# A change to a kernel

A Trainium2 kernel in raw Bass. Each change is traced through the code before it is run; then its result is given, and at the end why.

## The inputs

From the reference program:

~~~python
kernel_name = 'mk_adaln_d2_jaxref_r8_f9ac0c'
~~~

The reference program's inputs, by name, type and shape:

~~~text
L0_attn_J: float32 [4, 1024, 128]
L0_attn_W_Q: float32 [128, 128]
L0_attn_W_K: float32 [128, 128]
L0_attn_gamma: float32 [128]
L0_attn_beta: float32 [128]
L0_ffn_gate_w: float32 [8, 128]
L0_ffn_gate_b: float32 [8]
L0_ffn_w1: float32 [8, 128, 512]
L0_ffn_b1: float32 [8, 512]
L0_ffn_w2: float32 [8, 512, 128]
L0_ffn_b2: float32 [8, 128]
L0_c: float32 [4, 128]
L0_wmod: float32 [128, 768]
L1_attn_W_emb: float32 [2048, 128]
L1_attn_W_anchor: float32 [64, 64]
L1_attn_W_out: float32 [128, 1024]
L1_attn_b_out: float32 [128]
L1_ffn_w1_w: float32 [512, 128]
L1_ffn_w1_s: float32 [512]
L1_ffn_w2_w: float32 [512, 128]
L1_ffn_w2_s: float32 [512]
L1_ffn_h1_w: float32 [512, 512]
L1_ffn_h1_s: float32 [512]
L1_ffn_h2_w: float32 [512, 512]
L1_ffn_h2_s: float32 [512]
L1_ffn_w3_w: float32 [128, 512]
L1_ffn_w3_s: float32 [128]
L1_c: float32 [4, 128]
L1_wmod: float32 [128, 768]
~~~

## The kernel

This version passes the check below. Parts that the changes do not touch are left out, as marked.

~~~python
import itertools
from contextlib import ExitStack
import concourse.bass as bass
from concourse import mybir
ALU = mybir.AluOpType
ACT = mybir.ActivationFunctionType
F32 = mybir.dt.float32
F32R = mybir.dt.float32r
I32 = mybir.dt.int32
U32 = mybir.dt.uint32
X = mybir.AxisListType.X
B, N, D = 4, 1024, 128
T = N // 128
G, GT = 2, 4
GW = GT * 128
E, HC = 8, 4
H, DH, A = 16, 64, 64
AC = H * A // 128
# ... lines 19 to 24 left out
NT = WIDE + HALVES
# ... lines 26 to 33 left out
TINY = 2.938737e-39
# ... lines 35 to 44 left out
class Events:
    def __init__(self, sem, jobs, by=1):
        self.sem, self.jobs, self.by = sem, list(jobs), by
        self.at = {job: i for i, job in enumerate(self.jobs)}
        self.raised = 0
    def credit(self):
        return len(self.jobs) * self.by
    def now(self, job, b):
        return self.sem, ((b + 1) * len(self.jobs) + self.at[job] + 1) * self.by
    def before(self, job, b):
        return self.sem, (b * len(self.jobs) + self.at[job] + 1) * self.by
    def raise_(self, job):
        assert self.jobs[self.raised % len(self.jobs)] == job, (job, self.jobs[self.raised % len(self.jobs)])
        self.raised += 1
        return self.sem, self.by
class Spans(Events):
# ... lines 61 to 64 left out
    def now(self, s, b):
        return self.sem, sum(len(spans(i)) for i in range(b)) + s + 1
    def raise_(self, s):
        at = self.raised - len(spans(0))
        assert s == (at % G if at >= 0 else self.raised), (s, self.raised)
        self.raised += 1
        return self.sem, 1
class Once:
    def __init__(self, sem, jobs):
        self.sem, self.jobs = sem, list(jobs)
# ... lines 75 to 78 left out
    def raise_(self, job):
        assert self.jobs[self.raised] == job, (job, self.jobs[self.raised])
        self.raised += 1
        return self.sem, 1
def build(nc, ins, out):
    ctx = ExitStack()
    with ctx:
        def sb(name, shape, dt=F32):
            return ctx.enter_context(nc.sbuf_tensor(name, shape, dt))
        def sem(name):
            return ctx.enter_context(nc.semaphore(name))
# ... lines 90 to 96 left out
        anch = sb("anch", [128, 2, H * A], F32R)
# ... lines 98 to 101 left out
        ident = sb("ident", [128, 128])
# ... lines 103 to 105 left out
        ones = sb("ones", [128, 1])
# ... lines 107 to 150 left out
        sel = sb("sel", [128, T, E], F32R)
        tot = sb("tot", [128, E], F32R)
        tsum = sb("tsum", [128, E])
        gap = sb("gap", [128, T])
# ... lines 155 to 160 stand in the diff
        arena_at = nc.sbuf_base
        sb("arena", [128, 104 * 256])
        def at(name, kb, shape, dt=F32):
            return nc.alloc_sbuf_tensor_at(name, shape, dt, offset=arena_at + kb * 1024)
        hid = at("hid", 0, [128, 2, HC, 2, GW], F32R)
        hidc = at("hidc", 88, [128, 1, HC, 2, GW], F32R)
        attnT = at("attnT", 0, [128, AC, N])
        ring = at("ring", 32, [128, 4, GW])
# ... lines 169 to 175 left out
        a_raw = at("a_raw", 0, [128, H * A])
# ... lines 177 to 210 left out
        misc = at("misc", 60, [128, 2, GW])
        tmp = at("tmp", 64, [128, 2, GW])
        cmat = at("cmat", 68, [128, AC, 128])
        xb = at("xb", 72, [128, 2, T, 128])
        yb = at("yb", 80, [128, TOP_K, T, 128])
        ps = ctx.enter_context(nc.psum_tensor("ps", [128, 8, 512], F32))
# ... lines 217 to 220 left out
        gs2, ts, cs, bs, tiles_ = range(G), range(T), range(HC), range(B), range(NT)
        bgs = [(b, g) for b in bs for g in gs2]
# ... lines 223 to 273 left out
        out_stored = [[sem(f"out_stored{i}{g}") for g in gs2] for i in range(2)]
        gathered = [sem(f"gathered{s}") for s in spans(0)]
        pe_res = Events(sem("pe_res"), [("A", 0), ("h3T", 0), ("A", 1), ("h3T", 1), ("F", 0), ("F", 1)])
        pe_h2T = Spans(sem("pe_h2T"))
        pe_logits = Events(sem("pe_logits"), ts)
        pe_maxT = Events(sem("pe_maxT"), ts)
# ... lines 280 to 286 stand in the diff
            return [(g, part)] if part == "y" else [(g, part, c) for c in cs]
        ffn_order = [(0, "ab"), (0, "h1"), (1, "ab"), (0, "h2"), (1, "h1"), (0, "y"), (1, "h2"), (1, "y")]
        pe_ffn = Events(sem("pe_ffn"), [j for o in ffn_order for j in ffn_jobs(*o)])
        act_hi = Events(sem("act_hi"), [(g, c) for g in gs2 for c in cs])
        act_y0 = Spans(sem("act_y0"))
        act_hT = Spans(sem("act_hT"))
        act_maxT = Events(sem("act_maxT"), ts)
        act_exp = Events(sem("act_exp"), ts)
        act_attnT = Events(sem("act_attnT"), [(t, h) for t in ts for h in range(2)])
        act_zs = Events(sem("act_zs"), ["z"])
        act_y = Events(sem("act_y"), [("A", 0), ("A", 1), ("F", 0), ("F", 1)])
        act_h3T = Events(sem("act_h3T"), gs2)
        hidden_order = [o for o in ffn_order if o[1] != "y"]
        act_ffn = Events(sem("act_ffn"), [(g, p, c) for g, p in hidden_order for c in cs])
        var, norm, root = {}, {}, {}
        for k in ("L1a", "L1b"):
            for n, d in (("dve_var", var), ("dve_norm", norm), ("pool_rs", root)):
                ev = Events(sem(f"{n}_{k}"), gs2) if k == "L1b" else Spans(sem(f"{n}_{k}"))
# ... lines 305 to 307 left out
        dve_hT = Events(sem("dve_hT"), [("ffn", 0), ("ffn", 1)])
        dve_hTa = Spans(sem("dve_hTa"))
        dve_split = Events(sem("dve_split"), [(g, p, c) for g, p in hidden_order for c in cs])
        dve_res = Events(sem("dve_res"), [(p, g) for p in "AF" for g in gs2])
# ... lines 312 to 323 stand in the diff
        REST_PARTS = [(fab, 0), (fh1, 0), (fh1, 1024), (fh2, 0), (fh2, 1024), (fy, 0)]
        HT_BANKS = (6, 7, 0, 0)
        def hT_place(s, b):
            n = 128 * len(span(s, b))
# ... lines 328 to 331 left out
        set_free = {(0, "ab"): (pe_fin, ("O", 1)), (0, "h1"): (pe_fin, ("O", 1)),
# ... lines 333 to 358 left out
        def _(sp):
# ... lines 360 to 439 left out
            for j in range(NT + 2):
# ... lines 441 to 451 left out
                if j == LATE_LOADS:
                    load(w_emb[:, :], ins["w_emb"], l_emb)
                    load(w_oa[0:64, 0, 0:A], ins["w_anchor"], l_emb)
                    load(w_oa[64:128, :, :], ins["w_out"], l_emb)
            for b in bs:
                for g in gs2:
                    sp.wait_ge(*dve_res.now(("F", g), b))
                    load(by_tile(out[b])[:, g * GT:(g + 1) * GT, :], xb[:, b % 2, g * GT:(g + 1) * GT, :],
                         out_stored[b % 2][g])
            for i in range(2):
                for g in gs2:
                    sp.wait_ge(out_stored[i][g], 16 * B // 2)
        @block.gpsimd
        def _(pool):
            gp = nc.gpsimd
            gp.memset(ident[:, :], 0.0).then_inc(u_pool, 1)
            gp.memset(ones[:, :], 1.0).then_inc(u_pool, 1)
            gp.memset(ones_f[:, :], 1.0).then_inc(u_pool, 1)
            gp.memset(neghalf[:, :], -0.5).then_inc(u_pool, 1)
            gp.memset(oh_f[:, :], 0.0).then_inc(u_pool, 1)
            pool.wait_ge(u_pool, 5)
            gp.affine_select(out=ident[:, :], in_=ident[:, :], compare_op=ALU.not_equal, fill=1.0, base=0,
                             pattern=[[-1, 128]], channel_multiplier=1).then_inc(u_pool, 1)
            gp.affine_select(out=tri_f[:, :], in_=ones_f[:, :], compare_op=ALU.is_gt, fill=0.0, base=0,
                             pattern=[[1, 128]], channel_multiplier=-1).then_inc(u_pool, 1)
            for base in (0, -H):
                v = oh_f[:, :].rearrange("p (h a) -> p h a", h=H)
                gp.affine_select(out=v, in_=v, compare_op=ALU.not_equal, fill=1.0 if base else -1.0, base=base,
                                 pattern=[[-1, H], [0, A]], channel_multiplier=1).then_inc(u_pool, 1)
                pool.wait_ge(u_pool, 8 if base == 0 else 9)
            gp.memset(zeros[:, :, :], 0.0).then_inc(u_pool, 1)
            def rstd(k, b):
                pool.wait_ge(*dve_var[k].done(b))
                gp.tensor_tensor(rs[k][:, b, :], ve[k][:, :], neghalf[:, :], ALU.pow)\
                    .then_inc(*pool_rs[k].raise_(b))
            def scatter(b, part):
                pool.wait_ge(*act_h1.done((b, 1)))
                pool.wait_ge(*dve_pos.done(b))
                for t in part:
                    for k in range(TOP_K):
                        gp.indirect_dma_start(disp, bass.IndirectOffsetOnAxis(pos[:, b, k, t:t + 1].bitcast(U32), 0),
# ... lines 493 to 502 left out
            settled(gp.tensor_scalar(w_[:, 0:2, :], mj[:, 2], 0.0, 2.0, ALU.is_ge, ALU.mult))
            settled(gp.tensor_scalar(w_[:, 0:2, :], w_[:, 0:2, :], -1.0, None, ALU.add))
            settled(gp.tensor_tensor(w_[:, 2:4, :], w_[:, 0:2, :], mj[:, 2], ALU.mult))
            settled(gp.tensor_scalar(w_[:, 2:4, :], w_[:, 2:4, :], 0.25, None, ALU.max))
            settled(gp.tensor_tensor(mj[:, 2], w_[:, 0:2, :], w_[:, 2:4, :], ALU.mult))
            pool.wait_ge(l_ln, 32)
            settled(gp.tensor_tensor(r_[:, R_GG, :], mod[0:B, 0, 2, :], gb_rows[0:B, 0, :], ALU.mult))
            gp.tensor_tensor(r_[:, R_GBETA, :], mod[0:B, 0, 2, :], gb_rows[0:B, 1, :], ALU.mult).then_inc(pool_rows, 1)
# ... lines 511 to 515 left out
            gp.tensor_tensor(xa[:, 1], xa[:, 1], over_tiles(R_GBETA, 1, T), ALU.add).then_inc(pool_beta, 1)
# ... lines 517 to 519 left out
            for i in range(2):
                gp.tensor_tensor(parts[0][:, :, i, 1, :], raw[0][:, i], f(parts[0][:, :, i, 0, :]), ALU.subtract)\
# ... lines 522 to 526 left out
            def gather(b, places):
                for t, k in places:
# ... lines 529 to 531 left out
                    gp.indirect_dma_start(yb[:, k, t, :], None, ydisp,
                                          bass.IndirectOffsetOnAxis(ypos[:, b, k, t:t + 1].bitcast(U32), 0))\
                        .then_inc(gathered[s], 16)
            def rstd1(k, g, b):
                t_ = span_at(g, b) if k == "L1a" else slice(g * GT, (g + 1) * GT)
                pool.wait_ge(*var[k].now(g, b))
                gp.tensor_tensor(rs[k][:, 0, t_], ve[k][:, t_], neghalf[:, t_], ALU.pow).then_inc(*root[k].raise_(g))
            def modulate(s, b):
                pool.wait_ge(*norm["L1a"].now(s, b))
                h, n = hn[:, span_at(s, b), :], len(span(s, b))
                gp.tensor_tensor(h, h, over_tiles(R_C1A1, b, n), ALU.mult).then_inc(*pool_mul.raise_(s))
                pool.wait_ge(*pool_mul.now(s, b))
                gp.tensor_tensor(h, h, over_tiles(R_SA1, b, n), ALU.add).then_inc(*pool_h.raise_(s))
# ... lines 545 to 551 left out
            gather(0, places[0:8])
            prepared(0, 0)
            gather(0, places[8:10])
            prepared(1, 0)
# ... lines 556 to 562 stand in the diff
                if more:
# ... lines 564 to 575 stand in the diff
                        modulate(3, 0)
                    if more and t < T - 3:
                        gather(b + 1, places[2 * t:2 * t + 2])
                if more:
                    gather(b + 1, places[2 * (T - 3):])
                if more:
                    for g in gs2:
                        rstd1("L1a", g, b + 1)
                for g in gs2:
                    rstd1("L1b", g, b)
                if more:
                    pool.wait_ge(*dve_split.now((1, "ab", HC - 1), b))
                    for g in gs2:
                        modulate(g, b + 1)
        @block.scalar
        def _(act):
            sc = nc.scalar
            def copy(dst, src, scale=1.0):
                return sc.activation(dst, src, ACT.Copy, scale=scale)
            turns = itertools.cycle(range(4))
            def load_table(func):
                i = next(turns)
                sc.activation(unused[:, i:i + 1], ones[:, :], func)
            def from_psum(bank, dst, ev, job, func=ACT.Copy, n=GW, **kw):
                sc.activation(dst, ps[:, bank, 0:n], func, **kw).then_inc(*ev.raise_(job))
            def expert_hi(q):
# ... lines 602 to 604 left out
                copy(parts[q % 2][:, :, :, :, :].rearrange("p e w s n -> p w e s n")[:, :, :, 0, :], raw[q % 2][:, :, :, :])\
                    .then_inc(*w_hi.raise_(q))
            def normalize(k, src, dst, b, ev):
                act.wait_ge(*dve_nmr[k].done(b))
                for t in ts if b else range(GT, T):
                    last = sc.activation(dst[:, t, :], src[:, t, :], ACT.Identity, scale=rs[k][:, b, t:t + 1],
# ... lines 611 to 631 left out
            def gram_out(b):
# ... lines 633 to 635 left out
                copy(gs[:, :], ps[:, 1, 0:128]).then_inc(*act_gs.raise_(b))
# ... lines 637 to 649 left out
            def tanh(b):
# ... lines 651 to 653 left out
                sc.activation(th[:, :], gap[:, :], ACT.Tanh, scale=0.5).then_inc(*act_th.raise_(b))
            def raw_out(l):
                act.wait_ge(*pe_setup.done(f"raw{l}"))
                for j in range(2):
                    last = copy(mod[0:B, l, 3 * j:3 * j + 3, :].rearrange("p j d -> p (j d)"), ps[0:B, 2 + 2 * l + j, 0:384])
                last.then_inc(*act_raw.raise_(l))
            act.wait_ge(l_mod, 32)
            sc.activation(silu[:, :], silu[:, :], ACT.Silu).then_inc(u_silu, 1)
            act.wait_ge(u_pool, 5)
            load_table(ACT.Tanh)
            def first_half(b):
                for g in gs2:
                    h0T_out(b, g)
                for g in gs2:
# ... lines 668 to 679 left out
            for b in bs:
                zb_made(b)
                for g in gs2:
                    h1T_out(b, g)
                for g in gs2:
# ... lines 685 to 693 left out
            for i, (w, at_, n) in enumerate(L1_PARTS):
                copy(w[:, 0, :], ffn_raw[:, at_:at_ + n]).then_inc(*f_hi.raise_(i))
# ... lines 696 to 701 left out
            def gelu(j, c):
# ... lines 703 to 706 left out
                if c in ACT_HI:
                    if j >= 2:
                        act.wait_ge(*mp_s.done(j - 2))
                    sc.activation(ring[:, c, 0:n], ps[:, 2 + c, 0:n], ACT.Gelu, bias=bias)
                    from_psum(2 + c, hid[:, j % 2, c, 0, 0:n], ma_gelu, (j, c), ACT.Gelu, n, bias=bias)
                else:
                    from_psum(2 + c, ring[:, c, 0:n], ma_gelu, (j, c), ACT.Gelu, n, bias=bias)
# ... lines 714 to 731 left out
            def gates_scaled(b, s):
                act.wait_ge(*all_gathered(s, b))
                for t in span(s, b):
                    last = sc.activation(yb[:, 0, t, :], yb[:, 0, t, :], ACT.Copy, scale=wgt[:, b, 0, t:t + 1])
                last.then_inc(*act_y0.raise_(s))
            def hT_attn(b, s):
                bank, g, tok = hT_place(s, b)
                act.wait_ge(*pe_h2T.now(s, b))
                act.wait_ge(*pe_logits.before(T - 1, b))
                from_psum(bank, hTa[:, 0, g, tok], act_hT, s, n=128 * len(span(s, b)))
            def attnT_out(t, b):
                if t == 0:
# ... lines 744 to 751 stand in the diff
                    if c == 0:
                        act.wait_ge(*set_free[g, part][0].now(set_free[g, part][1], b))
                    act.wait_ge(*dve_prod.now((g, c), b))
                    copy(dst[:, c, 0, :], ring[:, 2 * (c % 2) + 1, :]).then_inc(*act_hi.raise_((g, c)))
                for c in cs:
                    act.wait_ge(*pe_ffn.now((g, "a" if part == "ab" else part, c), b))
                    if part == "ab":
                        if c >= 2:
                            act.wait_ge(*dve_prod.now((g, c - 2), b))
                        else:
                            act.wait_ge(*(dve_split.now((0, "h1", 2 * c), b) if g else pe_fin.now(("C", 3), b)))
                        sc.activation(ring[:, 2 * (c % 2), :], ps[:, ffn_bank(g, "a", c), :], ACT.Silu,
# ... lines 764 to 768 left out
                    else:
# ... lines 770 to 772 left out
                        if c in ACT_HI:
                            if c == 0 and (g, part) in set_free:
                                act.wait_ge(*set_free[g, part][0].now(set_free[g, part][1], b))
                            sc.activation(ring[:, c, :], ps[:, ffn_bank(g, part, c), :], ACT.Gelu, scale=fs[:, s:s + 1])
                            sc.activation(dst[:, c, 0, :], ps[:, ffn_bank(g, part, c), :], ACT.Gelu, scale=fs[:, s:s + 1])\
                                .then_inc(*act_ffn.raise_((g, part, c)))
                        else:
                            sc.activation(ring[:, c, :], ps[:, ffn_bank(g, part, c), :], ACT.Gelu, scale=fs[:, s:s + 1])\
# ... lines 781 to 783 left out
            def out_y(g, b):
                act.wait_ge(*pe_ffn.now((g, "y"), b))
                from_psum(ffn_bank(g, "y"), tmp[:, g, :], act_y, ("F", g), ACT.Copy, scale=col(GBS3, b))
            act.wait_ge(u_emb, 1)
            copy(a_raw[:, :], ps[:, 2:4, :].rearrange("p a n -> p (a n)"), scale=DH ** -0.5).then_inc(u_anch, 1)
            act.wait_ge(u_anch, 1)
            copy(anch[:, 0, :], a_raw[:, :]).then_inc(u_anch_hi, 1)
            load_table(ACT.Exp)
            act.wait_ge(u_emb, 2)
            copy(vout[:, 0:1024], ps[:, 4:6, :].rearrange("p a n -> p (a n)")).then_inc(u_vout, 1)
# ... lines 794 to 796 left out
            def maxT_out(t, b):
# ... lines 798 to 800 left out
                copy(mTs[:, :], ps[:, 1, 0:128]).then_inc(*act_maxT.raise_(t))
            maxT_out(0, 0)
            for b in bs:
                more = b + 1 < B
                for t in range(T + 2):
                    if b == 0 and t in (3, 5):
                        hT_attn(0, 2 + t // 5)
                    if 0 < t < T:
                        maxT_out(t, b)
                    if b == 0 and t == 1:
# ... lines 811 to 817 stand in the diff
                        attnT_out(t - 2, b)
                    if t < T:
# ... lines 820 to 826 stand in the diff
                        k0 = 2 + 2 * (t % 2)
                        sc.activation(ring[:, e0:e0 + 2, :], ps[:, k0:k0 + 2, :], ACT.Exp)\
                            .then_inc(*act_exp.raise_(t))
                    if b == 0 and t == 0:
# ... lines 831 to 833 left out
                if more:
                    for g in gs2:
                        gates_scaled(b + 1, g)
                for g in gs2:
                    act.wait_ge(*pe_fin.now(("O", g), b))
                    if g == 0:
                        act.wait_ge(*pe_res.before(("F", 1), b))
                    from_psum(2 + g, tmp[:, g, :], act_y, ("A", g), ACT.Identity, scale=col(GA1, b), bias=col(GABO, b))
# ... lines 842 to 848 stand in the diff
                def modulated():
                    act.wait_ge(*pe_res.now(("h3T", 1), b))
                    from_psum(0, misc[:, 1, :], act_h3T, 1, ACT.Identity, scale=col(C1B1, b), bias=col(SB1, b))
                hidden(0, "h1", b, modulated)
# ... lines 853 to 868 left out
        def _(dve):
# ... lines 870 to 873 left out
            def settle(own, ins_):
                chain = chains[own]
                chain[1] += 1
                ins_.then_inc(chain[0], 1)
                dve.wait_ge(chain[0], chain[1])
# ... lines 879 to 939 left out
            def centred(b):
# ... lines 941 to 944 left out
                v.scalar_tensor_tensor(pm[:, b % 2, :], ps[:, 1, 128:256], D ** -0.5, ident[:, :], ALU.mult, ALU.add)\
                    .then_inc(*dve_pm.raise_(b))
                dve.wait_ge(*dve_pm.done(b))
                settle(own, v.tensor_reduce(pmean[:, :], pm[:, b % 2, :], X, ALU.add))
# ... lines 949 to 956 left out
            def inner_stats(b):
                for g in gs2:
# ... lines 959 to 1013 left out
            SIZE, START, SHIFT, WIDE_AT, HALF_AT, PAST = 0, 1, 2, 3, 4, 5
            wide, half = slice(0, E), slice(E, 2 * E)
            def plan_tiles():
# ... lines 1017 to 1062 left out
                v.tensor_reduce(b2sel[:, :], ended[:, :, 0:E], X, ALU.add).then_inc(dve_meta, 1)
            def y_positions():
# ... lines 1065 to 1067 left out
                begin, step, from_, halves = mseg[:, WIDE_AT, wide], mseg[:, WIDE_AT, half], mseg[:, HALF_AT, wide], mseg[:, HALF_AT, half]
# ... lines 1069 to 1195 left out
            def split_expert(j, c):
# ... lines 1197 to 1201 left out
                if c in ACT_HI:
                    v.tensor_tensor(lo, ring[:, c, 0:n], f(hi), ALU.subtract).then_inc(*md_split.raise_((j, c)))
# ... lines 1204 to 1255 left out
            def residual(p, g, bank, b):
                x_ = xb[:, b % 2, g * GT:(g + 1) * GT, :]
                dve.wait_ge(*pe_res.now((p, g), b))
                v.tensor_tensor(x_, x_, ps[:, bank, :].rearrange("p (t d) -> p t d", t=GT), ALU.add)\
                    .then_inc(*dve_res.raise_((p, g)))
                if p == "A":
                    dve.wait_ge(*dve_res.now((p, g), b))
# ... lines 1263 to 1268 left out
            def hT_ffn(g, b):
# ... lines 1270 to 1272 left out
                split(b, hT[:, 0, g, :], hT[:, 1, g, :], misc[:, g, :], dve_hT, ("ffn", g))
            def neg_max(t, b):
                dve.wait_ge(*pe_logits.now(t, b))
# ... lines 1276 to 1280 left out
                settle(b, v.tensor_reduce(minus, ps[:, k0:k0 + 2, :].rearrange("p k (h a) -> p (k h) a", a=A), X, ALU.max,
                                          negate=True))
                settle(b, v.tensor_reduce(rounded, minus.unsqueeze(2), X, ALU.max, negate=True))
                both_ = f(m32[:, i, 0:4 * H]).rearrange("p (k h) -> p h k", k=2)[:, 0:H, :]
                v.tensor_reduce(f(m32[:, i, H:2 * H]), both_, X, ALU.add).then_inc(*dve_max.raise_(t))
            def exponentials(t):
                return ring[:, 2 * (t % 2):2 * (t % 2) + 2, :].rearrange("p k (h a) -> p (k h) a", a=A)
            def sums(t, b):
                dve.wait_ge(*act_exp.now(t, b))
                settle(b, v.tensor_reduce(lsum[:, :], exponentials(t), X, ALU.add))
                v.reciprocal(lrec[:, :], lsum[:, :]).then_inc(*dve_rec.raise_(t))
            def scaled(t, b):
                dve.wait_ge(*dve_rec.now(t, b))
                e = exponentials(t)
                to = e if t else misc[:, :, :].rearrange("p k (h a) -> p (k h) a", a=A)
                v.tensor_tensor(to, e, lrec[:, :].unsqueeze(2).broadcast_to([128, H, A]), ALU.mult)\
                    .then_inc(*dve_attn.raise_(t))
            def hidden(g, part, b, midway=None):
# ... lines 1299 to 1302 left out
                def remainder(c, slot):
                    v.tensor_tensor(dst[:, c, 1, :], ring[:, slot, :], f(dst[:, c, 0, :]), ALU.subtract)\
# ... lines 1305 to 1308 left out
                for c in cs:
                    dve.wait_ge(*act_ffn.now((g, part, c), b))
                    if part == "ab":
# ... lines 1312 to 1314 left out
                        elif g:
                            dve.wait_ge(*dve_split.now((0, "h1", 2 * c + 1), b))
                        slot = 2 * (c % 2) + 1
                        v.scalar_tensor_tensor(ring[:, slot, :], ps[:, ffn_bank(g, "b", c), :],
                                               fs[:, HC + c:HC + c + 1], ring[:, slot - 1, :], ALU.mult, ALU.mult)\
# ... lines 1320 to 1324 left out
                    else:
                        if c in ACT_HI:
                            remainder(c, c)
                        else:
                            split(b, dst[:, c, 0, :], dst[:, c, 1, :], ring[:, c, :], dve_split, (g, part, c))
# ... lines 1330 to 1332 left out
            v.tensor_reduce(rest[:, 0:1], rest[:, :], X, ALU.max).then_inc(*dve_setup.raise_("rest"))
            dve.wait_ge(*pe_setup.done("rest"))
            settle("rows", v.tensor_reduce(flag[:, :], ps[0:1, 0, 0:128], X, ALU.max))
# ... lines 1336 to 1351 left out
            for b in bs:
# ... lines 1353 to 1371 left out
                for t in range(4, T + 1):
                    if t < T:
                        neg_max(t, b)
                    if b == 0 and t == 4:
                        normalized("L1a", 3, 0)
                    if b == 0 and t == 5:
# ... lines 1378 to 1387 stand in the diff
                    dve.wait_ge(*pe_fin.now(("C", j), b))
                    src = ps[:, 2 + j, :].rearrange("p (k n) -> p k n", k=2)
                    for half in range(2):
                        p = slice(64 * half, 64 * half + 64)
                        last = v.tensor_tensor(cmat[p, 2 * j:2 * j + 2, :], src[p, :, half * 128:half * 128 + 128],
                                               srec[p, 2, 2 * j:2 * j + 2].unsqueeze(2).broadcast_to([64, 2, 128]),
                                               ALU.mult)
                    last.then_inc(*dve_c.raise_(j))
                if more:
                    for g in gs2:
                        combine(b + 1, g)
                residual("A", 0, 1, b)
# ... lines 1400 to 1405 left out
                residual("A", 1, 1, b)
# ... lines 1407 to 1424 left out
        def _(pe):
            te = nc.tensor
            def transposes(bank, srcs):
                for i, s in enumerate(srcs):
                    last_ = te.transpose(ps[:, bank, i * 128:(i + 1) * 128], s, ident[:, :])
                return last_
            def three(out_, w, x, first, last_, all_=True):
                te.matmul(out_, w(0), x(0), start=first, stop=False)
                if not all_:
                    return te.matmul(out_, w(0), x(1), start=False, stop=last_)
                te.matmul(out_, w(0), x(1), start=False, stop=False)
                return te.matmul(out_, w(1), x(0), start=False, stop=last_)
            def tiles(x, g):
                return [x[:, t, :] for t in range(g * GT, (g + 1) * GT)]
            def quarters(x):
                return [x[:, t * 128:(t + 1) * 128] for t in range(GT)]
# ... lines 1441 to 1445 left out
            def h0_back(b, g):
                pe.wait_ge(*act_h0T.done((b, g)))
                transposes(half_bank(g), quarters(h0T[:, b % 2, g, :])).then_inc(*pe_h0.raise_((b, g)))
            def gram(b):
                if b:
                    pe.wait_ge(*dve_pm.done(b - 1))
                for g in gs2:
                    pe.wait_ge(*act_h0.done((b, g)))
                    for t in range(g * GT, (g + 1) * GT):
                        last = te.matmul(ps[:, 1, 0:128], h0[:, t, :], h0[:, t, :], start=t == 0, stop=t == T - 1)
                last.then_inc(*pe_gram.raise_(b))
            def product(b):
                pe.wait_ge(*act_gs.done(b))
                te.matmul(ps[:, 1, 128:256], wwt[:, :], gs[:, :], start=True, stop=True).then_inc(*pe_P.raise_(b))
            def first_half(b):
                for g in gs2:
                    z_transposed(b, g)
                for g in gs2:
# ... lines 1464 to 1466 left out
            def rows_times(b, bank, mat, g, ev):
                for t in range(g * GT, (g + 1) * GT):
                    last = te.matmul(ps[:, bank + g, (t % GT) * 128:(t % GT + 1) * 128],
                                     h0T[:, b % 2, g, (t % GT) * 128:(t % GT + 1) * 128], mat, start=True, stop=True)
                last.then_inc(*ev.raise_((b, g)))
            def jn_raw(b):
# ... lines 1473 to 1475 left out
                for g in gs2:
                    rows_times(b, 2, pm[:, b % 2, :], g, pe_raw)
            def jn_centred(b, halves=gs2):
                pe.wait_ge(*dve_pcat.done(b))
                for g in halves:
# ... lines 1481 to 1487 left out
            def h1_back(b, g):
                pe.wait_ge(*act_h1T.done((b, g)))
                transposes(half_bank(g), quarters(h1T[:, b % 2, g, :])).then_inc(*pe_h1.raise_((b, g)))
            def gates(b):
                if b:
                    pe.wait_ge(*dve_rank.done(b - 1))
                for t in ts:
                    if t % GT == 0:
                        pe.wait_ge(*act_h1T.done((b, t // GT)))
                    last = te.matmul(ps[:, 6, t * E:(t + 1) * E],
# ... lines 1498 to 1515 left out
            for j, at_ in enumerate((1, 0)):
                last = te.matmul(ps[:, 1, j * B:(j + 1) * B], wm[:, 0, at_ * 128:(at_ + 1) * 128], silu[:, 0:4],
                                 start=True, stop=True)
            last.then_inc(*pe_setup.raise_("cols0"))
            for l in range(2):
                if l:
                    pe.wait_ge(l_mod1, 16)
                for j in range(2):
                    last = te.matmul(ps[0:B, 2 + 2 * l + j, 0:384], silu[:, 4 * l:4 * l + 4],
# ... lines 1525 to 1527 left out
            te.matmul(ps[:, 6, 0:128], wkq[:, 0, :], wkq[:, 1, :], start=True, stop=True).then_inc(*pe_setup.raise_("ww"))
            pe.wait_ge(u_pool, 7)
            for g in gs2:
                z_transposed(0, g)
            for g in gs2:
# ... lines 1533 to 1536 left out
            te.matmul(ps[:, 6, 0:256], ident[0:B, 0:1].broadcast_to([B, 128]),
# ... lines 1538 to 1542 left out
            for g in gs2:
                z_transposed(1, g)
            pe.wait_ge(*dve_setup.done("rows"))
            for j, (l, at_) in enumerate([(0, 4), (0, 3), (1, 2), (1, 4), (1, 3), (1, 5)]):
                te.transpose(ps[:, 6, j * B:(j + 1) * B], mod[0:B, l, at_, :], ident[0:B, 0:B])
            pe.wait_ge(*dve_setup.done("consts"))
            te.matmul(ps[:, 6, 128:256], ones_r[:, :], ltri[:, :], start=True, stop=True).then_inc(*pe_setup.raise_("cols"))
            for g in gs2:
# ... lines 1551 to 1554 left out
            for g in gs2:
# ... lines 1556 to 1559 left out
            for b in bs:
                if b:
                    if b + 1 < B:
                        jn_raw(b + 1)
                    for g in gs2:
# ... lines 1565 to 1568 left out
                for g in gs2:
# ... lines 1570 to 1573 left out
                if b + 2 < B:
                    for g in gs2:
                        z_transposed(b + 2, g)
                    for g in gs2:
# ... lines 1578 to 1582 left out
            te.matmul(ps[:, 6, COUNTS], ones_r[:, :], tot[:, :], start=True, stop=True).then_inc(pe_cnt, 1)
# ... lines 1584 to 1597 left out
            def second_product(j):
# ... lines 1599 to 1602 left out
                for c in cs:
                    pe.wait_ge(*md_split.done((j, c)))
                    last_ = three(ps[:, 6 + j % 2, 0:n], lambda i: wbuf[:, j % 3, 1, i, c * 128:(c + 1) * 128],
                                  lambda i: hid[:, j % 2, c, i, 0:n], c == 0, c == HC - 1)
                last_.then_inc(*mp_s.raise_(j))
            def y_transposed(j):
# ... lines 1609 to 1611 left out
                transposes(1, quarters(yT[:, j % 2, :])[0:width(j) // 128]).then_inc(*mp_y.raise_(j))
# ... lines 1613 to 1622 left out
            def h2_transposed(s, b):
                pe.wait_ge(*pool_h.now(s, b))
                if b:
                    pe.wait_ge(*(dve_res.now(("A", 1), b - 1) if s else act_h3T.now(1, b - 1)))
# ... lines 1627 to 1640 stand in the diff
                    pe.wait_ge(*dve_hTa.now(1, b))
                if t >= 3:
                    pe.wait_ge(*act_attnT.now((t - 3, 1), b))
                transposes(1, [f(m32[:, t % 2, :])]).then_inc(*pe_maxT.raise_(t))
            def shift(t, b):
                pe.wait_ge(*act_maxT.now(t, b))
                for h in range(2):
                    last_ = te.matmul(ps[:, 2 + 2 * (t % 2) + h, :], mTs[:, :], onehot[:, h * 512:(h + 1) * 512],
                                      start=False, stop=True, skip_group_check=True)
                last_.then_inc(*pe_shift.raise_(t))
            def attention(t, h):
                return ring[:, 2 * (t % 2) + h, :] if t else misc[:, h, :]
            def gather(t, b):
                pe.wait_ge(*dve_attn.now(t, b))
                if t == 0:
                    pe.wait_ge(*(dve_res.before(("F", 1), b) if b else dve_hTa.now(1, b)))
                for h in range(2):
# ... lines 1658 to 1665 stand in the diff
                        pe.wait_ge(*dve_hTa.now(2 + t // 3, b))
                    if h == 1 and t + 2 < T:
                        pe.wait_ge(*act_maxT.now(t + 2, b))
                    transposes(h, quarters(attention(t, h))).then_inc(*pe_attnT.raise_((t, h)))
            def outputs(g, ks, b):
                for k in ks:
                    if g == 0 and k % 2 == 0:
                        pe.wait_ge(*dve_c.now(k // 2, b))
                    last_ = te.matmul(ps[:, 2 + g, :], cmat[:, k, :], attnT[:, k, g * GW:(g + 1) * GW],
                                      start=k == 0, stop=k == AC - 1)
                if AC - 1 in ks:
# ... lines 1677 to 1684 stand in the diff
                if g:
                    pe.wait_ge(*act_h3T.now(0, b))
                transposes(0, quarters(misc[:, g, :])).then_inc(*pe_res.raise_(("h3T", g)))
            def bank_read(job, b):
                i = ffn_outs.index(job)
                if i < FFN_BANKS:
                    return act_y.now(("A", 1), b)
# ... lines 1692 to 1703 left out
            def hidden_layer(g, part, w, src, b, all_, midway=None):
                x = hset(sets[g, src])
                for pair in range(2):
                    if pair and midway:
                        midway()
                    for kc in cs:
                        pe.wait_ge(*dve_split.now((g, src, kc), b))
                        for o in (2 * pair, 2 * pair + 1):
# ... lines 1712 to 1714 left out
                            last_ = three(ps[:, ffn_bank(g, part, o), :], lambda i: w[:, i, at_:at_ + 128],
                                          lambda i: x[:, kc, i, :], kc == 0, kc == HC - 1, all_)
                            if kc == HC - 1:
                                last_.then_inc(*pe_ffn.raise_((g, part, o)))
            def last_layer(g, b, all_, midway=None):
                x = hset(sets[g, "h2"])
                pe.wait_ge(*bank_read((g, "y"), b))
                for kc in cs:
# ... lines 1723 to 1725 left out
                    last_ = three(ps[:, ffn_bank(g, "y"), :], lambda i: fy[:, i, kc * 128:(kc + 1) * 128],
                                  lambda i: x[:, kc, i, :], kc == 0, kc == HC - 1, all_)
                last_.then_inc(*pe_ffn.raise_((g, "y")))
            def ffn(b, more, all_):
# ... lines 1730 to 1741 left out
                if more:
                    logits(0, b + 1)
                    logits(1, b + 1)
# ... lines 1745 to 1750 left out
            te.transpose(ps[0:1, 0, 0:128], rest[:, 0:1], ident[:, :]).then_inc(*pe_setup.raise_("rest"))
# ... lines 1752 to 1754 left out
            for h in range(H):
                last = te.matmul(ps[:, 2 + h // 8, (h % 8) * A:(h % 8 + 1) * A],
                                 w_emb[0:64, h * 128:(h + 1) * 128], w_oa[0:64, 0, 0:A], start=True, stop=True)
            last.then_inc(u_emb, 1)
            for h in range(H):
                last = te.matmul(ps[:, 4 + h // 4, (h % 4) * 128:(h % 4 + 1) * 128],
# ... lines 1761 to 1769 left out
            def second_layer(all_):
                h2_transposed(0, 0)
                logits(0, 0)
                logits(1, 0)
# ... lines 1774 to 1776 left out
                for b in bs:
                    more = b + 1 < B
                    for t in range(T + 2):
                        if b == 0 and t in (3, 5):
                            h2_transposed(2 + t // 5, 0)
                        if t >= 2:
                            gather(t - 2, b)
                        if 0 < t < T:
# ... lines 1785 to 1806 stand in the diff
                                             vout[:, q * 256:(q + 1) * 256], start=True, stop=True)
                        last.then_inc(*pe_fin.raise_(("C", j)))
                    pe.wait_ge(*act_attnT.now((T - 1, 1), b))
                    outputs(0, range(AC), b)
                    outputs(1, range(1), b)
                    residual_transposed("A", 0, 1, b)
                    outputs(1, range(1, 7), b)
                    h3_transposed(0, b)
                    outputs(1, range(7, AC), b)
                    residual_transposed("A", 1, 1, b)
# ... lines 1817 to 1863 left out
~~~

## The check

Each version is built for the chip and then run in the instruction-level simulator with its race detector on. The run must end, and the outputs must be finite and agree with the reference within bounds. A version can fail by a data race, a semaphore race, a deadlock, NaN or inf, wrong values, a read of memory that it has not written, or a refusal by the build. The simulator fills memory that was never written with NaN and refuses most reads of bytes that still belong to an earlier tile.

## Change 1, to the kernel above

~~~diff
--- before.py
+++ after.py
@@ -155,6 +155,8 @@
         newton = sb("newton", [128, 2, T])
         th = sb("th", [128, T])
         m32 = sb("m32", [128, 2, 128], F32R)
+        part_sums = sb("part_sums", [128, AC, T])
+        colsum = sb("colsum", [128, AC])
         lsum = sb("lsum", [128, H])
         lrec = sb("lrec", [128, H])
         srec = sb("srec", [128, 3, AC])
@@ -280,7 +282,7 @@
         pe_shift = Events(sem("pe_shift"), ts)
         pe_z = Events(sem("pe_z"), ts)
         pe_attnT = Events(sem("pe_attnT"), [(t, h) for t in ts for h in range(2)])
-        pe_fin = Events(sem("pe_fin"), ["s"] + [("C", j) for j in range(4)] + [("O", g) for g in gs2])
+        pe_fin = Events(sem("pe_fin"), [("C", j) for j in range(4)] + [("O", g) for g in gs2])
         def ffn_jobs(g, part):
             if part == "ab":
                 return [(g, k, c) for c in cs for k in "ab"]
@@ -312,12 +314,10 @@
         dve_max = Events(sem("dve_max"), ts)
         dve_rec = Events(sem("dve_rec"), ts)
         dve_attn = Events(sem("dve_attn"), ts)
-        dve_srec = Events(sem("dve_srec"), ["s"])
         dve_c = Events(sem("dve_c"), range(4))
         dve_prod = Events(sem("dve_prod"), [(g, c) for g in gs2 for c in cs])
         pool_mul = Spans(sem("pool_mul"))
         pool_h = Spans(sem("pool_h"))
-        pool_asum = Events(sem("pool_asum"), range(1, T))
         every = [v for v in list(locals().values()) if isinstance(v, Events)]
         every = [v for i, v in enumerate(every) if v not in every[:i] and v not in ln_events] + ln_events
         u_rest = sem("rest_made")
@@ -556,7 +556,6 @@
             gather(0, places[10:14])
             for b in bs:
                 more = b + 1 < B
-                asum = misc[:, :, :].rearrange("p a n -> p (a n)")
                 if b == 0:
                     gather(0, places[14:16])
                     prepared(2, 0)
@@ -564,12 +563,6 @@
                     gather(b + 1, places[0:2])
                 for t in range(1, T):
                     pool.wait_ge(*dve_attn.now(t, b))
-                    if t == 1:
-                        pool.wait_ge(*pe_attnT.now((0, 1), b))
-                    else:
-                        pool.wait_ge(*pool_asum.now(t - 1, b))
-                    gp.tensor_tensor(asum, asum, ring[:, 2 * (t % 2):2 * (t % 2) + 2, :]
-                                     .rearrange("p a n -> p (a n)"), ALU.add).then_inc(*pool_asum.raise_(t))
                     if b == 0 and t == 1:
                         rstd1("L1a", 3, 0)
                     if b == 0 and t == 2:
@@ -744,8 +737,10 @@
                     act.wait_ge(*pe_ffn.before((1, "y"), b))
                 for h in range(2):
                     act.wait_ge(*pe_attnT.now((t, h), b))
-                    copy(attnT[:, 4 * h:4 * h + 4, t * 128:(t + 1) * 128],
-                         ps[:, h, :].rearrange("p (k n) -> p k n", k=4)).then_inc(*act_attnT.raise_((t, h)))
+                    for k in range(4):
+                        last = sc.activation(attnT[:, 4 * h + k, t * 128:(t + 1) * 128], ps[:, h, k * 128:(k + 1) * 128],
+                                             ACT.Copy, accum_out=part_sums[:, 4 * h + k, t:t + 1])
+                    last.then_inc(*act_attnT.raise_((t, h)))
             def hidden(g, part, b, midway=None):
                 dst = hset(sets[g, part])
                 def rounded_product(c):
@@ -811,7 +806,6 @@
                         gates_scaled(0, 2)
                     if t == T + 1:
                         act.wait_ge(*pe_z.now(T - 1, b))
-                        act.wait_ge(*pool_asum.now(T - 2, b))
                         act.wait_ge(*pe_attnT.now((T - 2, 1), b))
                         copy(ring[:, 0:2, :], ps[:, 6:8, :]).then_inc(*act_zs.raise_("z"))
                     if t >= 2:
@@ -820,7 +814,6 @@
                         act.wait_ge(*pe_shift.now(t, b))
                         if t >= 2:
                             act.wait_ge(*pe_attnT.now((t - 2, 1), b))
-                            act.wait_ge(*(pool_asum.now(t - 2, b) if t > 2 else dve_attn.now(0, b)))
                         else:
                             act.wait_ge(*dve_split.before((1, "h2", HC - 1), b))
                         e0 = 2 * (t % 2)
@@ -842,7 +835,7 @@
                     if g == 0:
                         load_table(ACT.Silu)
                         act.wait_ge(*pe_res.now(("h3T", 0), b))
-                        act.wait_ge(*pe_fin.now("s", b))
+                        act.wait_ge(*pe_attnT.now((0, 1), b))
                         from_psum(0, misc[:, 0, :], act_h3T, 0, ACT.Identity, scale=col(C1B1, b), bias=col(SB1, b))
                 hidden(0, "ab", b)
                 load_table(ACT.Gelu)
@@ -1378,10 +1371,10 @@
                         hT_attn(3, 0)
                     sums(t - 1, b)
                     scaled(t - 1, b)
-                dve.wait_ge(*pe_fin.now("s", b))
-                v.tensor_scalar(srec[:, 0, :], ps[:, 5, 0:AC], TINY, None, ALU.is_ge)
-                v.tensor_scalar(srec[:, 1, :], ps[:, 5, 0:AC], TINY, None, ALU.max).then_inc(*dve_srec.raise_("s"))
-                dve.wait_ge(*dve_srec.now("s", b))
+                dve.wait_ge(*act_attnT.now((T - 1, 1), b))
+                settle(b, v.tensor_reduce(colsum[:, :], part_sums[:, :, :], X, ALU.add))
+                v.tensor_scalar(srec[:, 0, :], colsum[:, :], TINY, None, ALU.is_ge)
+                settle(b, v.tensor_scalar(srec[:, 1, :], colsum[:, :], TINY, None, ALU.max))
                 settle(b, v.reciprocal(srec[:, 2, :], srec[:, 1, :]))
                 settle(b, v.tensor_tensor(srec[:, 2, :], srec[:, 2, :], srec[:, 0, :], ALU.mult))
                 for j in range(4):
@@ -1627,14 +1620,15 @@
                 elif s >= 2:
                     pe.wait_ge(*act_attnT.now((2 * s - 4, 0), b))
                 transposes(hT_place(s, b)[0], [hn[:, t, :] for t in span(s, b)]).then_inc(*pe_h2T.raise_(s))
-            def logits(t, b):
+            def logits(t, b, halves=range(2)):
                 pe.wait_ge(*dve_hTa.now(t // len(span(0, b)), b))
                 pe.wait_ge(*(act_exp.now(t - 2, b) if t >= 2 else act_ffn.before((1, "h2", 2 * t + 1), b)))
                 tok = slice((t % GT) * 128, (t % GT + 1) * 128)
-                for h in range(2):
+                for h in halves:
                     last_ = three(ps[:, 2 + 2 * (t % 2) + h, :], lambda i: hTa[:, i, t // GT, tok],
                                   lambda i: anch[:, i, h * 512:(h + 1) * 512], True, True)
-                last_.then_inc(*pe_logits.raise_(t))
+                if 1 in halves:
+                    last_.then_inc(*pe_logits.raise_(t))
             def max_transposed(t, b):
                 pe.wait_ge(*dve_max.now(t, b))
                 if b and t == 0:
@@ -1658,8 +1652,8 @@
                     last_ = te.matmul(ps[:, 6 + h, :], hn[:, t, :], attention(t, h),
                                       start=t == 0, stop=t == T - 1)
                 last_.then_inc(*pe_z.raise_(t))
-            def attn_transposed(t, b):
-                for h in range(2):
+            def attn_transposed(t, b, halves=range(2)):
+                for h in halves:
                     if t:
                         pe.wait_ge(*act_attnT.now((t - 1, h), b))
                     if b == 0 and h == 0 and t in (1, 3):
@@ -1677,8 +1671,8 @@
                     last_.then_inc(*pe_fin.raise_(("O", g)))
             def residual_transposed(p, g, bank, b):
                 pe.wait_ge(*act_y.now((p, g), b))
-                if p == "A":
-                    pe.wait_ge(*(dve_res.now(("A", 0), b) if g else dve_srec.now("s", b)))
+                if p == "A" and g:
+                    pe.wait_ge(*dve_res.now(("A", 0), b))
                 transposes(bank, quarters(tmp[:, g, :])).then_inc(*pe_res.raise_((p, g)))
             def h3_transposed(g, b):
                 pe.wait_ge(*norm["L1b"].now(g, b))
@@ -1785,22 +1779,19 @@
                             max_transposed(t, b)
                         if t == 1 and b:
                             residual_transposed("F", 1, ffn_bank(1, "y"), b - 1)
-                        if t >= 2:
+                        if 2 <= t < T - 1:
+                            for h in range(2):
+                                attn_transposed(t - 2, b, (h,))
+                                logits(t + 1, b, (h,))
+                        elif t >= 2:
                             attn_transposed(t - 2, b)
-                        if 2 <= t + 1 < T:
-                            logits(t + 1, b)
+                        elif t == 1:
+                            logits(2, b)
                         if 0 < t < T:
                             shift(t, b)
-                    pe.wait_ge(*pool_asum.now(T - 1, b))
-                    asum = misc[:, :, :].rearrange("p a n -> p (a n)")
-                    for k in range(AC):
-                        last = te.matmul(ps[:, 5, k:k + 1], asum[:, k * 128:(k + 1) * 128], ones[:, :], start=True, stop=True)
-                    last.then_inc(*pe_fin.raise_("s"))
                     pe.wait_ge(*act_zs.now("z", b))
                     zT = ring[:, 0:2, :].rearrange("p a n -> p (a n)")
                     for j in range(4):
-                        if j == 3:
-                            pe.wait_ge(*dve_srec.now("s", b))
                         for k in range(2):
                             q = 2 * j + k
                             last = te.matmul(ps[:, 2 + j, k * 256:(k + 1) * 256], zT[:, q * 128:(q + 1) * 128],
~~~

### Trace

1. Hunks, in order.
- New SBUF tensors `part_sums` [128, 8, 8] and `colsum` [128, 8], F32, 256 + 32 bytes per partition, declared before the arena.
- `pe_fin` loses job "s" (7 jobs become 6). `dve_srec` and `pool_asum` disappear.
- Pool no longer adds each attention tile into `misc`.
- ACT `attnT_out` becomes four `activation` calls per half, with `accum_out` into `part_sums`.
- ACT drops its `pool_asum`/`dve_attn` waits before the z copy and before `Exp`. The `h3T` write to `misc[:, 0]` waits on `pe_attnT (0,1)`.
- DVE builds `colsum` after `act_attnT (T-1,1)`, then `srec`, without PSUM bank 5.
- PE: `logits` and `attn_transposed` take `halves` and are interleaved by half. The bank 5 sum matmuls are gone, as are the `dve_srec` waits before C3 and before `residual_transposed("A", 0, ...)`.

2. Same quantity? The old sum was `asum[:, k*128:(k+1)*128]` against `ones`: output partition = column within block k, sum over tokens of all tiles. New: `attnT[:, 4*h+k, t*128:(t+1)*128]` has columns on partitions and tokens on the free axis. `accum_out` therefore gives the token sum of one tile in `part_sums[:, 4*h+k, t:t+1]`, and the reduce over X sums t = 0..7. For h=1, k=2, block 6 covers columns 768..895, equal to old k=6. The Trainium skill says the ACT accumulator adds fp32 results along the free dim, with SBUF or PSUM operands. Only rounding order differs.

3. Are all 64 slots written before the read? t runs 0..7 through `attnT_out(t - 2, b)` for loop t=2..9, h in 0,1, k in 0..3: 64 columns, each once per batch. The increment sits on the k=3 call, and the ACT queue is strict FIFO. DVE waits on `act_attnT.now((T - 1, 1), b)`, the last of 16 jobs. Could the three unsignalled calls or their accumulator outputs still be in flight? Each is an earlier ACT instruction than the signalled one, with the same form. If the accumulator is a separate instruction, which of the pair carries the increment cannot be read from the printed lines; a small risk remains.

4. `part_sums` across batches: can ACT in b+1 overwrite before DVE reads batch b? DVE order is `colsum`, `srec`, `cmat`, `dve_c`. PE `outputs(0, ...)` waits for `dve_c`, and ACT waits for `pe_fin.now(("O", g), b)` before starting b+1. Ordered.

5. DVE hazards. `settle(b, v.tensor_reduce(colsum...))` waits before `colsum` is read. The `is_ge` into `srec[:, 0]` is unsignalled, but the following `max` is settled, then the reciprocal is settled. By the time `srec[:, 0]` is read, later instructions in the same FIFO have completed. The operands are [128, 8] F32 SBUF and reduce a legal 3-D input. This closes.

6. `misc` readers and writers. Tile 0 attention is in `misc`; PE reads it in `gather(0)` and `attn_transposed(0)`. The `h3T` write waits `pe_attnT.now((0, 1), b)`, after both in PE order. DVE's later normalised rows in `misc` follow `act_attnT (7,1)`, and ACT reached that after `pe_attnT (0,1)`. Pool no longer touches `misc` here. Closed.

7. `ring` reuse without the Pool waits. `Exp` for t=2 writes slots 0:2, read earlier by DVE `sums(0)` and `scaled(0)`. The remaining wait `pe_attnT (0,1)` follows PE `gather(0)`, which waited `dve_attn.now(0, b)`. For t=5, slots 2:4 held tile 3. Its readers are DVE `sums(3)` and `scaled(3)`, then PE `gather(3)`, which waited `dve_attn.now(3, b)`, and `attn_transposed(3)`, all behind `pe_attnT (3,1)`. Tile 6 sits in slots 0:2 before the z copy; that copy waits `pe_attnT.now((T - 2, 1), b)`. Tile 7 slots 2:4 are rewritten only in `hidden`, behind `pe_fin (C,3)`, later in PE order than `attn_transposed(7)`. Closed.

8. Interleaved PE loop. t=0: no call. t=1: `logits(2)`. t=2: attn(0,h0), logits(3,h0), attn(0,h1), logits(3,h1). t=6: attn(4) and logits(7). t=7,8,9: attn(5), attn(6), attn(7). So logits 2..7 each occur once, and `pe_logits` is raised only when half 1 is present, in order; matmuls complete in program order, so h0 is covered.

9. Can it deadlock? At t=4, `logits(5,h0)` waits `act_exp.now(3)`. ACT raises that in its iteration 3, needing `pe_shift(3)` (PE iteration 3) and `pe_attnT (1,1)` (PE iteration 3). Neither needs `pe_attnT (2,1)`, now queued behind it. `attn_transposed(2,(1,))` then waits `act_maxT.now(4)`, whose `max_transposed(4)` was issued earlier in iteration 4; ACT does `maxT_out(4)` before `attnT_out(2)`. For b=0, t=3, `logits(4)` needs `dve_hTa(2)`; `attn_transposed(1, h0)` already waits for it. t=5 is the same with span 3. No cycle.

10. PSUM banks. `logits(t+1,h0)` writes bank 2+2((t+1)%2) earlier than before. Its last readers are `Exp(t-1)`, which is awaited, and DVE `neg_max(t-1)`, which precedes `pe_shift(t-1)` through `dve_max`, `pe_maxT`, `act_maxT`. Banks 0 and 1: `attn_transposed` still waits `act_attnT (t-1,h)`, now raised after the fourth read. Bank 1 also holds maxima, and h=1 waits `act_maxT`. Closed.

11. Bank 5 with C3. Previously C3 waited for DVE to read the sums; nothing writes sums there now. Remaining readers are `Exp(7)` and `neg_max(7)`, both before `act_zs`, which PE waits for. Closed.

12. `residual_transposed("A", 0, 1, b)` without `dve_srec`. Bank 1 was last read by ACT for attention tile 7, and PE waits `act_attnT.now((T - 1, 1), b)` first. The call also needs `act_y (A,0)`, which follows `outputs(0, ...)` and thus all of `dve_c`. Closed.

13. Pool ordering lost. Pool still waits `dve_attn.now(t, b)` each t. `rstd1` and `modulate` carry their own waits. `gather(b+1, ...)` overwrites `yb`, which `combine(b)` read; for b >= 1 DVE finished that before any `dve_attn` of batch b. Before the loop, the previous trip ended after `dve_split (1,"ab")`, also later than that combine. Its inner waits are left out.

14. Names and space. Printed uses of `pe_fin "s"`, `dve_srec` and `pool_asum` are all removed; `pe_fin` counts come from the list, raised C0..C3, O0, O1 in order. The arena moves by 288 bytes, a multiple of 32. The total cannot be formed.

15. Forecast: no fault is found. The riskiest access is DVE's read of `part_sums` written by accumulator outputs. It is closed by `dve.wait_ge(*act_attnT.now((T - 1, 1), b))` over FIFO ACT work, with reuse closed by `pe_fin ("O", g)`. A pass is expected, with a residual chance of a race around how the accumulator output is signalled.

Verdict before the run: it passes the check (chance of passing: 82 in 100).

### Result

The version passed the check. It also gave the right result on a Trainium2 chip.

## Why change 1 passed

A near version failed with a data race:

~~~text
PsumBankConflict: PSUM bank conflict (core 0): Activation READ(ps) and the earlier PE WRITE(ps) both use PSUM bank 1, partitions 0-31, and nothing orders them: the earlier instruction is PE instruction #1091 and engine Activation is only synchronized with PE instructions through #1084.
Prior Instruction I-7555 :  PE Matmult out=[dt.float32@ps_set+896:[[4096, 128], [1, 128]]] in=[dt.float32@ident_set:[[128, 128], [1, 128]], dt.float32@misc_97_set+896:[[1024, 128], [1, 128]]] start_tensor_calc=True stop_tensor_calc=True is_transpose=True tile_size=(128, 128) tile_position=(0, 0) 
[cut]
~~~

From that version to this one (the hunks that bear on the fault; 4 others are left out):

~~~diff
--- before.py
+++ after.py
@@ -1653,16 +1653,13 @@
                                       start=t == 0, stop=t == T - 1)
                 last_.then_inc(*pe_z.raise_(t))
-            def attn_transposed(t, b):
-                for h in range(2):
+            def attn_transposed(t, b, halves=range(2)):
+                for h in halves:
                     if t:
                         pe.wait_ge(*act_attnT.now((t - 1, h), b))
                     if b == 0 and h == 0 and t in (1, 3):
                         pe.wait_ge(*dve_hTa.now(2 + t // 3, b))
-                    last_first = h == 1 and t + 2 < T
-                    for i in (1, 2, 3, 0) if last_first else range(4):
-                        if last_first and i == 0:
-                            pe.wait_ge(*act_maxT.now(t + 2, b))
-                        last_ = te.transpose(ps[:, h, i * 128:(i + 1) * 128], quarters(attention(t, h))[i], ident[:, :])
-                    last_.then_inc(*pe_attnT.raise_((t, h)))
+                    if h == 1 and t + 2 < T:
+                        pe.wait_ge(*act_maxT.now(t + 2, b))
+                    transposes(h, quarters(attention(t, h))).then_inc(*pe_attnT.raise_((t, h)))
             def outputs(g, ks, b):
                 for k in ks:
~~~

The tightest spot is PSUM bank 1. `transposes(1, [f(m32[:, t % 2, :])])` puts the transposed maxima there, ACT copies them out with `copy(mTs[:, :], ps[:, 1, 0:128])`, and `attn_transposed` writes its h=1 half into the same bank.

In this version PE waits for ACT's copy of the maxima before any of the four transposes: `if h == 1 and t + 2 < T: pe.wait_ge(*act_maxT.now(t + 2, b))`, then `transposes(h, ...)`. So the h=1 transposes enter bank 1 only after ACT has read the maxima of tile t+2.

The near version used the order `(1, 2, 3, 0)` and waited only before i == 0, the quarter sharing columns 0:128. Quarters 1 to 3 avoid those bytes but not the bank. The message names a PE transpose writing `ps_set+896`: 896 = 512 + 384, bank 1, quarter 3, from `misc` (tile 0, h=1), against an ACT read of bank 1. That read is likely the `mTs` copy for tile 2.

The rule is the message's and the Trainium skill's PSUM page's: two engines conflict per bank and quadrant, disjoint columns included.

The new accumulator columns are held by FIFO ACT order and `dve.wait_ge(*act_attnT.now((T - 1, 1), b))`, and the run reported no race there.

The trace in hindsight. The forecast was right. Step 10 decided it: "h=1 waits `act_maxT`" is the line whose delay broke the near version, though the step did not say that the wait must precede all four quarters. Step 9 supplies its order, with `max_transposed(4)` issued earlier.

The result settles for the simulator the doubt in step 3 about the accumulator output's signalling; the chip's right result agrees but shows no ordering rule. Step 13 rested partly on left-out inner waits of Pool, and step 14 could not form the space total; the build accepted it.

To carry over. When PE transposes and an ACT read share a PSUM bank, check that the wait precedes the first write to that bank, not merely the write to the same columns.
